# A change to a kernel

A Trainium2 kernel in raw Bass. Each change is traced through the code before it is run; then its result is given, and at the end why.

## The inputs

From the reference program:

~~~python
kernel_name = 'mk_xattn_ffn_d1_seqx_r4_7ee2a3'
~~~

The reference program's inputs, by name, type and shape:

~~~text
x: float32 [8, 512, 256]
ctx_1024: float32 [8, 64, 256]
mask_Bx1xSxS2_ik1: int32 [8, 1, 512, 64]
L0_xattn_WQ: float32 [256, 256]
L0_xattn_bQ: float32 [256]
L0_xattn_WK: float32 [256, 256]
L0_xattn_bK: float32 [256]
L0_xattn_WV: float32 [256, 256]
L0_xattn_bV: float32 [256]
L0_xattn_WO: float32 [256, 256]
L0_xattn_bO: float32 [256]
L0_ffn_gate_w: float32 [2, 256]
L0_ffn_w1: float32 [2, 256, 1024]
L0_ffn_b1: float32 [2, 1024]
L0_ffn_w2: float32 [2, 1024, 256]
L0_ffn_b2: float32 [2, 256]
L0_ffn_sw1: float32 [256, 1024]
L0_ffn_sb1: float32 [1024]
L0_ffn_sw2: float32 [1024, 256]
L0_ffn_sb2: float32 [256]
~~~

## The kernel

This version passes the check below. Parts that the changes do not touch are left out, as marked.

~~~python
import concourse.bass as bass
from concourse import mybir
# ... lines 3 to 8 stand in the diff
AX = mybir.AxisListType
P = 128
def attention_and_routed_ffn(nc, x, ctx, mask, WQ, bQ, WK, bK, WV, bV, WO, bO,
                             gate_w, w1, b1, w2, b2, sw1, sb1, sw2, sb2, out):
    B, S, C = x.shape
    KEYS = ctx.shape[1]
    H, D = 16, 16
    E, HID = w1.shape[0], w1.shape[3]
    KC = C // P
    TB = S // P
    NT = B * TB
    HC = HID // P
# ... lines 21 to 23 left out
    ROW = C + 1
# ... lines 25 to 39 left out
    with es:
        def sb(name, shape, dt=F32):
            return es.enter_context(nc.sbuf_tensor(name, shape, dt))
        def sem(name):
            return es.enter_context(nc.semaphore(name))
        X = sb("X", [P, NT, C])
# ... lines 46 to 52 left out
        xh = sb("xh", [P, TB, C])
        xT = sb("xT", [P, KC, S])
# ... lines 55 to 57 left out
        Zn = sb("Zn", [P, TB, C])
        ZT = xT
        row = sb("row", [P, TB, ROW])
        stage1 = sb("stage1", [P, KC, HID])
        stage2 = sb("stage2", [P, HC, C])
        a1h = sb("a1h", [P, KC, HID], F32R)
        a1l = sb("a1l", [P, KC, HID], F32R)
        a2h = sb("a2h", [P, HC, C], F32R)
        a2l = sb("a2l", [P, HC, C], F32R)
        x2h = sb("x2h", [P, KC, S], F32R)
        x2l = sb("x2l", [P, KC, S], F32R)
        hf = sb("hf", [P, 2, S])
        hh = sb("hh", [P, HC, S], F32R)
        hl = sb("hl", [P, HC, S], F32R)
# ... lines 72 to 81 left out
        gw_b = sb("gw_b", [P, E, C])
        crow = sb("crow", [P, E, C])
        crow_cur = sb("crow_cur", [P, C])
        bq_c = sb("bq_c", [P, KC])
        bk_c = sb("bk_c", [P, KC])
        b1_c = sb("b1_c", [P, E, HC])
# ... lines 88 to 95 stand in the diff
        tok_f = sb("tok_f", [P, NT])
        tok_r = sb("tok_r", [P, NT])
        tile_i = sb("tile_i", [P, ROUTED], I32)
        tile_f = sb("tile_f", [P, ROUTED])
# ... lines 100 to 103 left out
        stA, stB = sb("stA", [P, TB, 6]), sb("stB", [P, TB, 6])
        mvA, mvB = sb("mvA", [P, TB, 2]), sb("mvB", [P, TB, 2])
        rsA, rsB = sb("rsA", [P, TB]), sb("rsB", [P, TB])
        rv, rt = sb("rv", [P, TB]), sb("rt", [P, TB])
# ... lines 108 to 115 stand in the diff
        ids = sb("ids", [P, TB], I32)
        ps = es.enter_context(nc.psum_tensor("ps", [P, 8, 512], F32))
        U = [ps[:, 0, :], ps[:, 1, :]]
        Sb = ps[:, 2:4, :]
        A = [ps[:, 4, :], ps[:, 5, :]]
# ... lines 121 to 128 stand in the diff
            t_ctx t_k t_v t_const t_T1 t_q t_s t_PT t_z t_ZT t_wo t_rank t_T2 t_up t_down""".split()
        s = {n: sem(n) for n in names}
        def halves(bank):
            return bank.rearrange("p (j c) -> p j c", c=C)
        rbc = [hf[:, :, :].rearrange("p a n -> p (a n)").rearrange("p (c m) -> p c m", m=P),
               row[:, :, :].rearrange("p a n -> p (a n)")[:, 0:HC * P].rearrange("p (c m) -> p c m", m=P)]
        w2e = X[:, NT // 2:NT, :].rearrange("p (e j) c -> p e j c", e=E)
        block = es.enter_context(nc.Block())
        @block.sync
        def _(sp):
# ... lines 139 to 144 left out
            sp.dma_start(w2e, w2.rearrange("e p j c -> p e j c")).then_inc(s["d_w2e"], 16)
# ... lines 146 to 152 left out
            sp.wait_ge(s["p_fill"], 2)
            sp.dma_start(sorted_rows.rearrange("(p r) c -> p r c", p=P),
                         fill[:, :].unsqueeze(1).broadcast_to([P, SLOTS // P, ROW])).then_inc(s["d_fill"], 16)
            sp.wait_ge(s["t_const"], 2)
# ... lines 157 to 163 left out
            def routed_in(t):
                e = sp.value_load(exp_i[0:1, bass.ds(t, 1)], min_val=0, max_val=E - 1)
# ... lines 166 to 169 left out
                sp.wait_ge(s["p_ids"], t + 1)
# ... lines 171 to 174 left out
                sp.wait_ge(s["p_rgc"], t + 1)
                sp.dma_start(crow_cur[:], crow[:, bass.ds(e, 1), :].rearrange("p e c -> p (e c)")).then_inc(s["d_crow"], 16)
            with sp.Fori(0, B - 1) as b:
# ... lines 178 to 182 left out
            with sp.Fori(1, ROUTED) as t:
# ... lines 184 to 187 left out
        def _(pool):
            g = nc.gpsimd
            g.memset(ones[:], 1.0).then_inc(s["p_ident"], 1)
            g.memset(dmask[:], 1.0).then_inc(s["p_ident"], 1)
            pool.wait_ge(s["p_ident"], 2)
            g.affine_select(out=ident[:], in_=ones[:], compare_op=ALU.is_equal, fill=0.0, base=0,
                            pattern=[[-1, P]], channel_multiplier=1).then_inc(s["p_ident"], 1)
            g.affine_select(out=tri[:], in_=ones[:], compare_op=ALU.is_gt, fill=0.0, base=0,
                            pattern=[[1, P]], channel_multiplier=-1).then_inc(s["p_ident"], 1)
            pool.wait_ge(s["p_ident"], 4)
            for r in range(2):
                g.affine_select(out=dmask[64 * r:64 * r + 64, :], in_=dmask[64 * r:64 * r + 64, :], compare_op=ALU.is_ge,
                                fill=0.0, base=0, pattern=[[-D, 4]], channel_multiplier=1).then_inc(s["p_dmask"], 1)
            pool.wait_ge(s["p_dmask"], 2)
            for r in range(2):
                g.affine_select(out=dmask[64 * r:64 * r + 64, :], in_=dmask[64 * r:64 * r + 64, :], compare_op=ALU.is_ge,
                                fill=0.0, base=D - 1, pattern=[[D, 4]], channel_multiplier=-1).then_inc(s["p_dmask"], 1)
            pool.wait_ge(s["p_dmask"], 4)
            g.memset(vblk[:], 0.0).then_inc(s["p_vz"], 1)
            pool.wait_ge(s["p_vz"], 1)
            vv = vblk[:, :, :].rearrange("p b (r w) -> p b r w", w=ZW)
            g.memset(vv[0:KEYS, :, :, D:D + 1], 1.0).then_inc(s["p_vz"], 1)
            g.memset(vv[KEYS:P, :, :, ZW - 1:ZW], 1.0).then_inc(s["p_vz"], 1)
            pool.wait_ge(s["p_vz"], 3)
            pool.wait_ge(s["d_mask"], 16)
            g.tensor_scalar(cap[:], cap[:, :, :].bitcast(I32), 0.0, -2e30, ALU.is_equal, ALU.mult).then_inc(s["p_cap0"], 1)
            pool.wait_ge(s["p_cap0"], 1)
            g.tensor_scalar(cap[:], cap[:], 1e30, MASKED, ALU.add, ALU.max).then_inc(s["p_cap"], 1)
            g.iota(tok_i[:], pattern=[[S, B], [1, TB]], base=0, channel_multiplier=TB).then_inc(s["p_tabs"], 1)
            g.iota(ord_i[:], pattern=[[P, NT]], base=0, channel_multiplier=1).then_inc(s["p_tabs"], 1)
            g.iota(tile_i[:], pattern=[[S, ROUTED]], base=0, channel_multiplier=0).then_inc(s["p_tabs"], 1)
            g.memset(sel[:], 0.0).then_inc(s["p_sel0"], 1)
            g.memset(R[:], 0.0).then_inc(s["p_sel0"], 1)
            g.memset(fill[:, 0:C], 0.0).then_inc(s["p_fill"], 1)
            g.memset(fill[:, C:ROW].bitcast(I32), NOBODY).then_inc(s["p_fill"], 1)
            def keys_of(b):
                pool.wait_ge(s["v_kT"], 2)
                pool.wait_ge(s["p_dmask"], 4)
                pool.wait_ge(s["v_vb"], 16)
                pool.wait_ge(s["p_vz"], 3)
                pool.wait_ge(s["d_x"], b * 16 + 16)
                pool.wait_ge(s["d_vec"], 7 * 16)
                pool.wait_ge(s["v_xh"], b + 1)
                g.tensor_tensor(X[:, bass.ds(b * TB, TB), :], X[:, bass.ds(b * TB, TB), :],
                                bo_b[:, :].unsqueeze(1).broadcast_to([P, TB, C]), ALU.add).then_inc(s["p_xb"], 1)
            def keys_build(b, first):
# ... lines 234 to 236 left out
                g.tensor_tensor(kblk[:], kT[:, :, bass.ds(b * KEYS, KEYS)].unsqueeze(2).broadcast_to([P, KC, 4, KEYS]),
                                dmask[:, :].unsqueeze(1).unsqueeze(3).broadcast_to([P, KC, 4, KEYS]),
                                ALU.mult).then_inc(s["p_kb"], 1)
                g.tensor_copy(vcur[:], vblk[:, bass.ds(b, 1), :].rearrange("p b w -> p (b w)")).then_inc(s["p_kb"], 1)
            def subtract_max(b, i):
                pool.wait_ge(s["v_max"], b * 4 + i + 1)
# ... lines 243 to 251 stand in the diff
                pool.wait_ge(s["d_fill"], 16)
                pool.wait_ge(s["p_rowid"], f + 1)
                pool.wait_ge(s["v_slot"], f + 1)
                for j in range(TB):
                    g.indirect_dma_start(out=sorted_rows, out_offset=bass.IndirectOffsetOnAxis(ap=slot_i[:, j:j + 1], axis=0),
                                         in_=row[:, j, :], in_offset=None).then_inc(s["d_scat"], 16)
                pool.wait_ge(s["d_scat"], f * 64 + 64)
            def attention(b, first):
# ... lines 260 to 281 stand in the diff
            pool.wait_ge(s["p_vz"], 3)
            attention(0, True)
# ... lines 284 to 291 stand in the diff
            g.memset(rg[:, 2:4, :], 0.0).then_inc(s["p_rgc"], 1)
            pool.wait_ge(s["p_ids"], 1)
            with pool.Fori(0, ROUTED) as t:
                pool.compute_val(t * 16 + 16)
                pool.wait_ge(s["d_xg"], 16)
                pool.wait_ge(s["d_xg"], t * 16 + 16)
                g.tensor_copy(ids[:], xg[:, :, C].bitcast(I32)).then_inc(s["p_ids"], 1)
                pool.compute_val(t + 2)
                pool.wait_ge(s["d_res"], 16 * B)
                pool.wait_ge(s["p_ids"], t + 2)
                for j in range(TB):
                    g.indirect_dma_start(out=rg[:, j, :], out_offset=None, in_=resid,
                                         in_offset=bass.IndirectOffsetOnAxis(ap=ids[:, j:j + 1], axis=0),
                                         bounds_check=N - 1, oob_is_err=False).then_inc(s["d_rg"], 16)
# ... lines 306 to 313 stand in the diff
                    pool.wait_ge(s["v_y"], t * 4 + (4 * B + j + 1))
                    g.indirect_dma_start(out=outf, out_offset=bass.IndirectOffsetOnAxis(ap=ids[:, j:j + 1], axis=0),
                                         in_=rg[:, j, :], in_offset=None,
                                         bounds_check=N - 1, oob_is_err=False).then_inc(s["d_out"], 16)
                pool.wait_ge(s["d_out"], t * 64 + 64)
        @block.scalar
        def _(act):
# ... lines 321 to 326 left out
            act.dma_start(gw_b[:], gate_w.partition_broadcast(P)).then_inc(s["d_vec"], 16)
            act.dma_start(crow[:], b2.partition_broadcast(P)).then_inc(s["d_vec"], 16)
            act.dma_start(crow_cur[:], sb2.partition_broadcast(P)).then_inc(s["d_vec"], 16)
            act.dma_start(b1_cur[:], sb1).then_inc(s["d_b1"], 16)
# ... lines 331 to 337 stand in the diff
                    a.activation(qT[:, m, :], A[m], ACT.Identity, bias=bq_c[:, m:m + 1]).then_inc(s["a_qT"], 1)
            def expo(b, i):
                act.wait_ge(s["p_sub"], b * 4 + i + 1)
                a.activation(SC[:, i % 2, :], SC[:, i % 2, :], ACT.Exp).then_inc(s["a_exp"], 1)
            def probs_T(b, i):
                for hlf in range(2):
                    act.wait_ge(s["t_PT"], b * 8 + 2 * i + hlf + 1)
                    if i > 0 and hlf == 0:
                        act.wait_ge(s["t_z"], b * 4 + i)
                    a.activation(PT[:, 4 * hlf:4 * hlf + 4, :].rearrange("p a n -> p (a n)"), A[hlf], ACT.Copy).then_inc(s["a_PT"], 1)
            def z_T(b):
                for k in range(KC):
                    act.wait_ge(s["t_ZT"], b * 2 + k + 1)
                    a.activation(ZT[:, k, :], A[k], ACT.Copy).then_inc(s["a_ZT"], 1)
            def ffn_in_high(f):
                for k in range(KC):
                    act.wait_ge(s["t_T2"], f * 2 + k + 1)
                    a.activation(x2h[:, k, :], A[k], ACT.Copy).then_inc(s["a_x2h"], 1)
# ... lines 356 to 403 stand in the diff
            act.wait_ge(s["d_stage1"], 32)
            a.activation(a1h[:], stage1[:], ACT.Copy).then_inc(s["a_w1h"], 1)
            def routed(t, last):
                f = t + B
                ffn_in_high(f)
                act.wait_ge(s["d_b1"], t * 16 + 32)
                for c in range(HC):
                    hidden(f, c)
                    if c == 2:
                        act.wait_ge(s["d_stage2"], t * 16 + 32)
                        act.wait_ge(s["t_down"], f * 4)
                        a.activation(a2h[:], stage2[:], ACT.Copy).then_inc(s["a_w2h"], 1)
                if not last:
                    act.wait_ge(s["d_stage1"], t * 16 + 48)
                    a.activation(a1h[:], stage1[:], ACT.Copy).then_inc(s["a_w1h"], 1)
            with act.Fori(0, ROUTED - 1) as t:
# ... lines 420 to 422 left out
        def _(dve):
            v = nc.vector
            def inverse_root(b, mv, rs, done):
                v.tensor_scalar(rv[:], mv[:, :, 1], EPS, None, ALU.add).then_inc(done, 1)
                dve.wait_ge(done, b * RSTEPS + 1)
                v.tensor_scalar(rs[:, :].bitcast(I32), rv[:, :].bitcast(I32), -0.5, float(0x5F3759DF),
                                ALU.mult, ALU.add).then_inc(done, 1)
                dve.wait_ge(done, b * RSTEPS + 2)
                for k in range(NEWTON):
                    v.tensor_tensor(rt[:], rs[:], rs[:], ALU.mult).then_inc(done, 1)
                    dve.wait_ge(done, b * RSTEPS + 3 * k + 3)
                    v.scalar_tensor_tensor(out=rt[:], in0=rt[:], scalar=-0.5, in1=rv[:], op0=ALU.mult, op1=ALU.mult).then_inc(done, 1)
                    dve.wait_ge(done, b * RSTEPS + 3 * k + 4)
                    v.scalar_tensor_tensor(out=rs[:], in0=rt[:], scalar=1.5, in1=rs[:], op0=ALU.add, op1=ALU.mult).then_inc(done, 1)
                    dve.wait_ge(done, b * RSTEPS + 3 * k + 5)
            def norm1(b):
# ... lines 439 to 442 left out
                last.then_inc(s["v_st1"], 1)
                dve.compute_val(b + 1)
                dve.wait_ge(s["v_st1"], 1)
                dve.wait_ge(s["v_st1"], b + 1)
                for i in range(TB):
                    last = v.bn_aggr(mvA[:, i, :], stA[:, i, :])
                last.then_inc(s["v_mv1"], 1)
                dve.wait_ge(s["v_mv1"], b + 1)
                inverse_root(b, mvA, rsA, s["v_rs1"])
                if not isinstance(b, int) or b > 0:
                    dve.wait_ge(s["t_T1"], b * 2)
                for i in range(TB):
                    last = v.tensor_scalar(xh[:, i, :], X[:, bass.ds(b * TB + i, 1), :].rearrange("p a c -> p (a c)"),
                                           mvA[:, i, 0:1], rsA[:, i:i + 1], ALU.subtract, ALU.mult)
                last.then_inc(s["v_xh"], 1)
            def masked_max(b, i, first):
                dve.wait_ge(s["t_s"], b * 4 + i + 1)
                if i >= 2:
                    dve.wait_ge(s["t_PT"], b * 8 + 2 * i - 2)
                elif not first:
                    dve.wait_ge(s["t_PT"], b * 8 - 4 + 2 * i)
                sc = SC[:, i % 2, :].rearrange("p (h k) -> p h k", k=KEYS)
                v.tensor_tensor(sc, Sb.rearrange("p s (h k) -> p (s h) k", k=KEYS),
                                cap[:, bass.ds(b * TB + i, 1), :].broadcast_to([P, H, KEYS]), ALU.min).then_inc(s["v_min"], 1)
                dve.wait_ge(s["v_min"], b * 4 + i + 1)
                v.tensor_reduce(mx[:, i % 2, :], sc, AX.X, ALU.max).then_inc(s["v_max"], 1)
            def normalise(b, i):
                dve.wait_ge(s["t_z"], b * 4 + i + 1)
                z = Zb[i % 2][:, 0:H * (D + 1)].rearrange("p (h w) -> p h w", w=D + 1)
                v.reciprocal(rec[:, i % 2, :], z[:, :, D]).then_inc(s["v_rec"], 1)
                dve.wait_ge(s["v_rec"], b * 4 + i + 1)
                v.tensor_tensor(Zn[:, i, :].rearrange("p (h d) -> p h d", d=D), z[:, :, 0:D],
                                rec[:, i % 2, :].unsqueeze(2).broadcast_to([P, H, D]), ALU.mult).then_inc(s["v_zn"], 1)
            def attended(b):
                dve.wait_ge(s["p_xb"], b + 1)
                for h in range(2):
                    dve.wait_ge(s["t_wo"], b * 2 + h + 1)
                    xs = X[:, bass.ds(b * TB + 2 * h, 2), :]
                    v.tensor_tensor(xs, halves(A[h]), xs, ALU.add).then_inc(s["v_x1"], 1)
            def norm2(b, first):
                dve.wait_ge(s["v_x1"], 2)
                dve.wait_ge(s["v_x1"], b * 2 + 2)
# ... lines 485 to 494 left out
                inverse_root(b, mvB, rsB, s["v_rs2"])
                if not first:
                    dve.wait_ge(s["d_scat"], b * 64)
                    dve.wait_ge(s["t_T2"], b * 2)
# ... lines 499 to 515 stand in the diff
                r = Zb[1][:, 0:TB]
                v.scalar_tensor_tensor(out=slotA[:], in0=r, scalar=-1.0, in1=tok_f[:, bass.ds(f * TB, TB)],
                                       op0=ALU.mult, op1=ALU.add).then_inc(s["v_sa"], 1)
                v.tensor_tensor(slotB[:], sel[:, 0:TB], tok_r[:, bass.ds(f * TB, TB)], ALU.mult).then_inc(s["v_sb"], 1)
                v.tensor_reduce(rsum[:], sel[:, 0:TB], AX.X, ALU.add).then_inc(s["v_rsum"], 1)
                dve.wait_ge(s["v_sa"], f + 1)
# ... lines 522 to 535 stand in the diff
                v.tensor_tensor(xs, U[d % 2][:, 0:C], xs, ALU.add).then_inc(s["v_y"], 1)
            def split_low(w):
                if w == 1:
                    v.tensor_tensor(a1l[:], stage1[:], a1h[:, :, :].bitcast(F32), ALU.subtract).then_inc(s["v_w1l"], 1)
                else:
                    v.tensor_tensor(a2l[:], stage2[:], a2h[:, :, :].bitcast(F32), ALU.subtract).then_inc(s["v_w2l"], 1)
# ... lines 542 to 579 stand in the diff
                for d in range(2):
                    last = v.tensor_copy(ctxT2[:, k, :, d, :], src)
                last.then_inc(s["v_ctxT"], 1)
            norm1(0)
            dve.wait_ge(s["d_vec"], 8 * 16)
            for m in range(KC):
                dve.wait_ge(s["t_k"], m + 1)
                v.tensor_scalar(kT[:, m, :], Zb[m], bk_c[:, m:m + 1], 0.25, ALU.add, ALU.mult).then_inc(s["v_kT"], 1)
            dve.wait_ge(s["p_vz"], 3)
            vb = vblk[:, :, :].rearrange("p b (r o w) -> p b r o w", o=2, w=D + 1)
            vbank = [U[0], U[1], Sb[:, 0, :], Sb[:, 1, :]]
            for b in range(B):
# ... lines 592 to 594 left out
                for o in range(2):
                    q = slice(64 * o, 64 * o + 64)
                    v.tensor_tensor(vb[q, b, :, o, 0:D], src[q, :, o, :], bias[q, :, o, :], ALU.add).then_inc(s["v_vb"], 1)
            v.tensor_scalar(rb1[:], b1_c[:], 0.0, None, ALU.max).then_inc(s["v_rb1"], 1)
            dve.wait_ge(s["p_tabs"], 3)
            v.tensor_copy(tok_f[:], ord_i[:]).then_inc(s["v_tok"], 1)
            v.tensor_copy(tile_f[:], tile_i[:])
            dve.wait_ge(s["v_tok"], 1)
            v.tensor_scalar(tok_r[:], tok_f[:], -1.0, float(SLOTS - 1), ALU.mult, ALU.add).then_inc(s["v_tokr"], 1)
            v.tensor_tensor(crow_cur[:], crow_cur[:], crow[:, 0, :], ALU.add).then_inc(s["v_cvec"], 1)
            dve.wait_ge(s["v_cvec"], 1)
            v.tensor_tensor(crow_cur[:], crow_cur[:], crow[:, 1, :], ALU.add).then_inc(s["v_cvec"], 1)
            dve.wait_ge(s["v_cvec"], 2)
            dve.wait_ge(s["v_tokr"], 1)
            dve.wait_ge(s["p_cap"], 1)
            dve.wait_ge(s["p_sel0"], 2)
            attention(0, True, False)
            for e in range(E):
                dve.wait_ge(s["t_const"], e + 1)
                v.tensor_tensor(crow[:, 1 - e, :], U[e][:, 0:C], crow_cur[:], ALU.add).then_inc(s["v_crow"], 1)
            dve.wait_ge(s["a_w1h"], 1)
            split_low(1)
            dve.wait_ge(s["a_w2h"], 1)
            split_low(2)
# ... lines 619 to 633 stand in the diff
            for d in range(TB):
                shared_out(B - 1, d)
# ... lines 636 to 642 stand in the diff
                if not last:
                    dve.wait_ge(s["a_w1h"], t + 3)
                    split_low(1)
                    ffn_in_low(f + 1)
                dve.wait_ge(s["p_rgc"], t + 2)
                for d in range(TB):
                    dve.wait_ge(s["t_down"], f * 4 + d + 1)
                    v.tensor_tensor(rg[:, d, :], U[d % 2][:, 0:C], rg[:, d, :], ALU.add).then_inc(s["v_y"], 1)
            with dve.Fori(0, ROUTED - 1) as t:
                routed(t, False)
            routed(ROUTED - 1, True)
# ... lines 654 to 666 stand in the diff
                    pe.wait_ge(s["a_xT"], b * 2 + 2)
                    for k in range(KC):
                        last = T.matmul(A[m], wq[:, k, P * m:P * m + P], xT[:, k, :], start=(k == 0), stop=(k == KC - 1))
                    last.then_inc(s["t_q"], 1)
            def scores(b, i, first):
                if i == 0:
                    pe.wait_ge(s["a_qT"], b * 2 + 2)
                    pe.wait_ge(s["p_kb"], b * 2 + 2)
                    if not first:
                        pe.wait_ge(s["v_min"], b * 4)
                else:
                    pe.wait_ge(s["v_min"], b * 4 + i)
                for k in range(KC):
                    for st in range(2):
                        q = slice(64 * st, 64 * st + 64)
                        last = T.matmul(Sb[:, st, C * k:C * k + C], qT[q, k, P * i:P * i + P],
                                        kblk[q, k, :, :].rearrange("p j n -> p (j n)"), start=True, stop=True)
                last.then_inc(s["t_s"], 1)
            def probs_T(b, i, first):
                pe.wait_ge(s["a_exp"], b * 4 + i + 1)
                if i > 0:
                    pe.wait_ge(s["a_PT"], b * 8 + 2 * i)
                elif not first:
                    pe.wait_ge(s["v_x2l"], b * 2)
                for hlf in range(2):
                    for j in range(4):
                        q = 4 * hlf + j
                        last = T.transpose(A[hlf][:, P * j:P * j + P], SC[:, i % 2, P * q:P * q + P], ident[:])
                    last.then_inc(s["t_PT"], 1)
            def values(b, i, first):
                pe.wait_ge(s["a_PT"], b * 8 + 2 * i + 2)
                if i >= 2:
                    pe.wait_ge(s["v_zn"], b * 4 + i - 1)
                elif not first:
                    pe.wait_ge(s["v_zn"], b * 4 - 1 + i)
                    pe.wait_ge(s["v_slot"], b)
                for st in range(2):
                    for k in range(KC):
                        for jj in range(2):
                            q = (st * 2 + k) * 2 + jj
                            r = 4 * k + 2 * st + jj
                            last = T.matmul(Zb[i % 2][:, ZW * r:ZW * r + ZW], PT[:, q, :], vcur[:, ZW * r:ZW * r + ZW],
                                            start=True, stop=True)
                last.then_inc(s["t_z"], 1)
            def z_T(b):
                pe.wait_ge(s["v_zn"], b * 4 + 4)
                pe.wait_ge(s["a_PT"], b * 8 + 8)
                for k in range(KC):
                    for i in range(TB):
                        last = T.transpose(A[k][:, P * i:P * i + P], Zn[:, i, P * k:P * k + P], ident[:])
                    last.then_inc(s["t_ZT"], 1)
            def project_out(b):
                pe.wait_ge(s["a_ZT"], b * 2 + 2)
                for h in range(2):
                    for j in range(2):
                        i = 2 * h + j
                        for k in range(KC):
                            last = T.matmul(A[h][:, C * j:C * j + C], ZT[:, k, P * i:P * i + P], wo[:, k, :],
                                            start=(k == 0), stop=(k == KC - 1))
                    last.then_inc(s["t_wo"], 1)
            def rank(f):
                pe.wait_ge(s["v_sel"], f + 1)
# ... lines 729 to 736 stand in the diff
            def ffn_in_T(f, src):
                for k in range(KC):
                    for i in range(TB):
                        last = T.transpose(A[k][:, P * i:P * i + P], src[:, i, P * k:P * k + P], ident[:])
                    last.then_inc(s["t_T2"], 1)
            def shared_in_T(f):
                pe.wait_ge(s["v_row"], f * 4 + 4)
                pe.wait_ge(s["a_qT"], f * 2 + 4)
                ffn_in_T(f, row)
            def up(f, c, routed=False):
                if c == 0:
                    pe.wait_ge(s["v_x2l"], f * 2 + 2)
                if c < 2 and routed:
                    pe.wait_ge(s["v_y"], f * 4 - 1 + c)
                if c >= 2:
                    pe.wait_ge(s["a_hf"], f * 8 + c - 1)
                n = 0
                for k in range(KC):
                    for w, xx in ((a1h, x2h), (a1h, x2l), (a1l, x2h)):
                        last = T.matmul(U[c % 2], w[:, k, P * c:P * c + P], xx[:, k, :], start=(n == 0), stop=(n == 3 * KC - 1))
                        n += 1
# ... lines 758 to 764 stand in the diff
                    pe.wait_ge(s["v_y"], f * 4 + d - 1)
                n = 0
                for c in range(HC):
                    for hid, w in ((hh, a2h), (hh, a2l), (hl, a2h)):
# ... lines 769 to 823 stand in the diff
            pe.wait_ge(s["d_ctx"], 16)
            for k in range(KC):
                for j in range(TB):
                    last = T.transpose(A[k][:, P * j:P * j + P], ctx_nat[:, j, P * k:P * k + P], ident[:])
                last.then_inc(s["t_ctx"], 1)
            pe.wait_ge(s["d_wk"], 16)
            for m in range(KC):
                pe.wait_ge(s["v_ctxT"], 2)
                for k in range(KC):
                    last = T.matmul(Zb[m].rearrange("p (b n) -> p b n", n=KEYS), wk[:, k, P * m:P * m + P], ctxT2[:, k, :, 0, :],
# ... lines 834 to 836 left out
            vbank = [U[0], U[1], Sb[:, 0, :], Sb[:, 1, :]]
            for b in range(B):
                for k in range(KC):
                    last = T.matmul(vbank[b // 2][:, (b % 2) * C:(b % 2) * C + C], ctxT2[:, k, b, :, :].rearrange("p d n -> p (d n)"),
                                    wv[:, k, :], start=(k == 0), stop=(k == KC - 1))
                if b % 2 == 1:
# ... lines 843 to 854 stand in the diff
            pe.wait_ge(s["v_x1"], f * 2 + 2)
            ffn_in_T(f, row)
            for c in range(HC):
                up(f, c)
            pe.wait_ge(s["d_xg"], 16)
            pe.wait_ge(s["v_x2l"], f * 2 + 2)
            ffn_in_T(B, xg)
            for d in range(TB):
                down(f, d)
            def routed(t, last):
                f = t + B
                pe.wait_ge(s["v_w1l"], t + 2)
                for c in range(HC):
                    up(f, c, True)
                if not last:
                    pe.wait_ge(s["d_xg"], t * 16 + 32)
                    pe.wait_ge(s["v_x2l"], f * 2 + 2)
                    ffn_in_T(f + 1, xg)
                pe.wait_ge(s["v_w2l"], t + 2)
                for d in range(TB):
                    down(f, d)
            with pe.Fori(0, ROUTED - 1) as t:
# ... lines 877 to 882 left out
def _laid_out(name, a):
# ... lines 884 to 888 left out
    if short in ("bQ", "bK", "sb1"):
        return a.reshape(-1, P).T
# ... lines 891 to 911 left out
~~~

## The check

Each version is built for the chip and then run in the instruction-level simulator with its race detector on. The run must end, and the outputs must be finite and agree with the reference within bounds. A version can fail by a data race, a semaphore race, a deadlock, NaN or inf, wrong values, a read of memory that it has not written, or a refusal by the build. The simulator fills memory that was never written with NaN and refuses most reads of bytes that still belong to an earlier tile.

## Change 1, to the kernel above

~~~diff
--- before.py
+++ after.py
@@ -3,6 +3,7 @@
 from contextlib import ExitStack
 F32 = mybir.dt.float32
 F32R = mybir.dt.float32r
+BF16 = mybir.dt.bfloat16
 I32 = mybir.dt.int32
 ALU = mybir.AluOpType
 ACT = mybir.ActivationFunctionType
@@ -88,8 +89,8 @@
         b1_cur = sb("b1_cur", [P, HC])
         rb1 = sb("rb1", [P, E, HC])
         ident = sb("ident", [P, P])
-        tri = sb("tri", [P, P])
-        ones = sb("ones", [P, P])
+        tri = sb("tri", [P, P], BF16)
+        ones = sb("ones", [P, P], BF16)
         dmask = sb("dmask", [P, 4])
         tok_i = sb("tok_i", [P, NT], I32)
         ord_i = sb("ord_i", [P, NT], I32)
@@ -108,8 +109,8 @@
         mx = sb("mx", [P, 2, H])
         rec = sb("rec", [P, 2, H])
         gsc = sb("gsc", [P, TB, E])
-        sel = sb("sel", [P, TB + 1])
-        R = sb("R", [P, 1])
+        sel = sb("sel", [P, TB + 1], BF16)
+        R = sb("R", [P, TB + 1], BF16)
         rsum = sb("rsum", [P, 1])
         slotA, slotB = sb("slotA", [P, TB]), sb("slotB", [P, TB])
         slot_i = sb("slot_i", [P, TB], I32)
@@ -121,8 +122,8 @@
         Zb = [ps[:, 6, :], ps[:, 7, :]]
         names = """d_x d_ctx d_wk d_wv d_wq d_wo d_mask d_vec d_w2e d_stage1 d_stage2 d_b1 d_fill d_res
             d_scat d_xg d_rg d_crow d_out
-            p_ident p_dmask p_tabs p_cap0 p_cap p_fill p_vz p_kb p_xb p_sub p_rowid p_hl p_ids p_rgc p_sel0
-            v_ctxT v_kT v_vb v_tok v_tokr v_cvec v_rb1 v_crow0 v_crow v_st1 v_mv1 v_rs1 v_xh v_min v_max v_x2l v_hh
+            p_ident p_dmask p_tabs p_cap0 p_cap p_fill p_vz p_kb p_xb p_sub p_rowid p_ids p_rgc p_sel0
+            v_ctxT v_kT v_vb v_tok v_tokr v_cvec v_rb1 v_crow0 v_crow v_st1 v_mv1 v_rs1 v_xh v_min v_max v_x2l v_hh v_hl
             v_rec v_zn v_y v_x1 v_st2 v_mv2 v_rs2 v_row v_gate v_sel v_sa v_sb v_slot v_rsum v_R v_n0 v_exp
             v_expi v_w1l v_w2l v_rbx
             a_rbc a_xT a_qT a_exp a_PT a_ZT a_x2h a_hf a_w1h a_w2h
@@ -243,9 +244,6 @@
                 sc = SC[:, i % 2, :].rearrange("p (h k) -> p h k", k=KEYS)
                 g.tensor_tensor(sc, sc, mx[:, i % 2, :].unsqueeze(2).broadcast_to([P, H, KEYS]),
                                 ALU.subtract).then_inc(s["p_sub"], 1)
-            def hidden_low(f, c):
-                pool.wait_ge(s["v_hh"], f * 8 + c + 1)
-                g.tensor_tensor(hl[:, c, :], hf[:, c % 2, :], hh[:, c, :].bitcast(F32), ALU.subtract).then_inc(s["p_hl"], 1)
             def scatter(f):
                 pool.wait_ge(s["v_row"], f * 4 + 4)
                 g.tensor_copy(row[:, :, C].bitcast(I32), tok_i[:, bass.ds(f * TB, TB)]).then_inc(s["p_rowid"], 1)
@@ -260,22 +258,11 @@
                 keys_build(b, first)
                 keys_of(b)
                 subtract_max(b, 0)
+                subtract_max(b, 1)
                 if not first:
                     scatter(b - 1)
-                    hidden_low(b - 1, 0)
-                    hidden_low(b - 1, 1)
-                subtract_max(b, 1)
-                if not first:
-                    hidden_low(b - 1, 2)
-                    hidden_low(b - 1, 3)
-                    hidden_low(b - 1, 4)
                 subtract_max(b, 2)
-                if not first:
-                    hidden_low(b - 1, 5)
-                    hidden_low(b - 1, 6)
                 subtract_max(b, 3)
-                if not first:
-                    hidden_low(b - 1, 7)
             pool.wait_ge(s["v_kT"], 2)
             pool.wait_ge(s["p_dmask"], 4)
             pool.wait_ge(s["v_vb"], 16)
@@ -284,8 +271,6 @@
             with pool.Fori(1, B) as b:
                 attention(b, False)
             scatter(B - 1)
-            for c in range(HC):
-                hidden_low(B - 1, c)
             pool.wait_ge(s["t_ctx"], 2)
             pool.wait_ge(s["t_v"], 4)
             g.memset(rg[:, 0:2, :], 0.0).then_inc(s["p_ids"], 1)
@@ -306,8 +291,6 @@
                 pool.wait_ge(s["d_rg"], t * 64 + 64)
                 pool.wait_ge(s["d_crow"], t * 16 + 16)
                 g.tensor_tensor(rg, rg, crow_cur[:, :].unsqueeze(1).broadcast_to([P, TB, C]), ALU.add).then_inc(s["p_rgc"], 1)
-                for c in range(HC):
-                    hidden_low(t + B, c)
                 for j in range(TB):
                     pool.compute_val(t * 4 + (4 * B + j + 1))
                     pool.wait_ge(s["v_y"], 4 * B)
@@ -331,7 +314,8 @@
             def queries_T(b):
                 for k in range(KC):
                     act.wait_ge(s["t_T1"], b * 2 + k + 1)
-                    a.activation(xT[:, k, :], A[k], ACT.Copy).then_inc(s["a_xT"], 1)
+                    act.wait_ge(s["t_wo"], b * 2)
+                    a.activation(xT[:, k, :], Sb[:, k, :], ACT.Copy).then_inc(s["a_xT"], 1)
             def project_q(b):
                 for m in range(KC):
                     act.wait_ge(s["t_q"], b * 2 + m + 1)
@@ -356,48 +340,52 @@
             def hidden(f, c):
                 act.wait_ge(s["t_up"], f * 8 + c + 1)
                 if c >= 2:
-                    act.wait_ge(s["p_hl"], f * 8 + c - 1)
+                    act.wait_ge(s["v_hl"], f * 8 + c - 1)
                 a.activation(hf[:, c % 2, :], U[c % 2], ACT.Relu, bias=b1_cur[:, c:c + 1]).then_inc(s["a_hf"], 1)
-            def attention(b, first):
-                queries_T(b)
+            def attention(b, first, last):
                 project_q(b)
                 if not first:
-                    ffn_in_high(b - 1)
+                    f = b - 1
+                    ffn_in_high(f)
+                    hidden(f, 0)
                 expo(b, 0)
                 if not first:
-                    hidden(b - 1, 0)
-                    hidden(b - 1, 1)
-                    hidden(b - 1, 2)
+                    hidden(f, 1)
+                    hidden(f, 2)
+                probs_T(b, 0)
                 expo(b, 1)
                 if not first:
-                    hidden(b - 1, 3)
-                probs_T(b, 0)
-                if not first:
-                    hidden(b - 1, 4)
+                    hidden(f, 3)
+                    hidden(f, 4)
                 expo(b, 2)
-                if not first:
-                    hidden(b - 1, 5)
                 probs_T(b, 1)
                 if not first:
-                    hidden(b - 1, 6)
-                    hidden(b - 1, 7)
+                    hidden(f, 5)
+                probs_T(b, 2)
                 expo(b, 3)
-                probs_T(b, 2)
+                if not first:
+                    hidden(f, 6)
+                    hidden(f, 7)
                 probs_T(b, 3)
                 z_T(b)
+                if not last:
+                    queries_T(b + 1)
             act.wait_ge(s["d_vec"], 8 * 16)
             act.wait_ge(s["v_rb1"], 1)
             for e in range(E):
                 a.activation(rbc[e], rb1[:, e, :].unsqueeze(2).broadcast_to([P, HC, P]), ACT.Copy).then_inc(s["a_rbc"], 1)
-            attention_first = True
-            attention(0, attention_first)
+            for k in range(KC):
+                act.wait_ge(s["t_T1"], k + 1)
+                a.activation(xT[:, k, :], Sb[:, k, :], ACT.Copy).then_inc(s["a_xT"], 1)
+            attention(0, True, False)
             act.wait_ge(s["d_stage1"], 16)
             a.activation(a1h[:], stage1[:], ACT.Copy).then_inc(s["a_w1h"], 1)
             act.wait_ge(s["d_stage2"], 16)
             a.activation(a2h[:], stage2[:], ACT.Copy).then_inc(s["a_w2h"], 1)
             act.wait_ge(s["d_b1"], 16)
-            with act.Fori(1, B) as b:
-                attention(b, False)
+            with act.Fori(1, B - 1) as b:
+                attention(b, False, False)
+            attention(B - 1, False, True)
             ffn_in_high(B - 1)
             for c in range(HC):
                 hidden(B - 1, c)
@@ -499,17 +487,15 @@
                 for i in range(TB):
                     v.tensor_scalar(row[:, i, 0:C], X[:, bass.ds(b * TB + i, 1), :].rearrange("p a c -> p (a c)"),
                                     mvB[:, i, 0:1], rsB[:, i:i + 1], ALU.subtract, ALU.mult).then_inc(s["v_row"], 1)
-            def gate(b, first):
+            def gate(b, e):
                 dve.wait_ge(s["v_row"], b * 4 + 4)
-                for e in range(E):
-                    for i in range(TB):
-                        if e > 0:
-                            dve.wait_ge(s["v_gate"], b * 8 + i + 1)
-                        v.tensor_tensor_reduce(out=Zn[:, i, :], in0=row[:, i, 0:C], in1=gw_b[:, e, :], scale=1.0, scalar=0.0,
-                                               op0=ALU.mult, op1=ALU.add, accum_out=gsc[:, i, e:e + 1]).then_inc(s["v_gate"], 1)
+                for i in range(TB):
+                    if e > 0:
+                        dve.wait_ge(s["v_gate"], b * 8 + i + 1)
+                    v.tensor_tensor_reduce(out=Zn[:, i, :], in0=row[:, i, 0:C], in1=gw_b[:, e, :], scale=1.0, scalar=0.0,
+                                           op0=ALU.mult, op1=ALU.add, accum_out=gsc[:, i, e:e + 1]).then_inc(s["v_gate"], 1)
+            def choose(b):
                 dve.wait_ge(s["v_gate"], b * 8 + 8)
-                if not first:
-                    dve.wait_ge(s["t_rank"], b)
                 v.tensor_tensor(sel[:, 0:TB], gsc[:, :, 1], gsc[:, :, 0], ALU.is_gt).then_inc(s["v_sel"], 1)
             def slots(f):
                 dve.wait_ge(s["t_rank"], f + 1)
@@ -522,14 +508,16 @@
                 dve.wait_ge(s["v_sb"], f + 1)
                 v.tensor_tensor(slot_i[:], slotA[:], slotB[:], ALU.add).then_inc(s["v_slot"], 1)
                 dve.wait_ge(s["v_rsum"], f + 1)
-                v.tensor_tensor(R[:], R[:], rsum[:], ALU.add).then_inc(s["v_R"], 1)
+                v.tensor_tensor(R[:], R[:], rsum[:, :].broadcast_to([P, TB + 1]), ALU.add).then_inc(s["v_R"], 1)
             def ffn_in_low(f):
                 for k in range(KC):
                     dve.wait_ge(s["a_x2h"], f * 2 + k + 1)
                     v.tensor_tensor(x2l[:, k, :], A[k], x2h[:, k, :].bitcast(F32), ALU.subtract).then_inc(s["v_x2l"], 1)
-            def hidden_high(f, c, first=False):
+            def hidden_split(f, c):
                 dve.wait_ge(s["a_hf"], f * 8 + c + 1)
                 v.tensor_copy(hh[:, c, :], hf[:, c % 2, :]).then_inc(s["v_hh"], 1)
+                dve.wait_ge(s["v_hh"], f * 8 + c + 1)
+                v.tensor_tensor(hl[:, c, :], hf[:, c % 2, :], hh[:, c, :].bitcast(F32), ALU.subtract).then_inc(s["v_hl"], 1)
             def shared_out(f, d):
                 dve.wait_ge(s["t_down"], f * 4 + d + 1)
                 xs = X[:, bass.ds(f * TB + d, 1), :].rearrange("p a c -> p (a c)")
@@ -542,38 +530,42 @@
             def attention(b, first, last):
                 masked_max(b, 0, first)
                 if not first:
-                    slots(b - 1)
-                    ffn_in_low(b - 1)
-                    hidden_high(b - 1, 0)
-                    hidden_high(b - 1, 1)
+                    f = b - 1
+                    ffn_in_low(f)
                 masked_max(b, 1, first)
                 if not first:
-                    for c in (2, 3, 4):
-                        hidden_high(b - 1, c)
+                    gate(f, 0)
+                    hidden_split(f, 0)
+                    gate(f, 1)
+                    hidden_split(f, 1)
+                    choose(f)
+                    hidden_split(f, 2)
+                masked_max(b, 2, first)
+                if not first:
+                    slots(f)
                 normalise(b, 0)
-                masked_max(b, 2, first)
-                if not first:
-                    hidden_high(b - 1, 5)
+                if not first:
+                    hidden_split(f, 3)
+                    hidden_split(f, 4)
+                masked_max(b, 3, first)
+                if not first:
+                    hidden_split(f, 5)
                 normalise(b, 1)
-                if not first:
-                    hidden_high(b - 1, 6)
-                masked_max(b, 3, first)
-                if not first:
-                    hidden_high(b - 1, 7)
-                normalise(b, 2)
-                if not first:
-                    shared_out(b - 1, 0)
                 if not last:
                     norm1(b + 1)
+                if not first:
+                    hidden_split(f, 6)
+                    hidden_split(f, 7)
+                normalise(b, 2)
                 normalise(b, 3)
                 if not first:
-                    shared_out(b - 1, 1)
-                    shared_out(b - 1, 2)
+                    shared_out(f, 0)
+                    shared_out(f, 1)
+                    shared_out(f, 2)
                 attended(b)
                 if not first:
-                    shared_out(b - 1, 3)
+                    shared_out(f, 3)
                 norm2(b, first)
-                gate(b, first)
             for k in range(KC):
                 dve.wait_ge(s["t_ctx"], k + 1)
                 src = A[k].rearrange("p (b n) -> p b n", n=KEYS)
@@ -619,15 +611,18 @@
             with dve.Fori(1, B - 1) as b:
                 attention(b, False, False)
             attention(B - 1, False, True)
+            ffn_in_low(B - 1)
+            gate(B - 1, 0)
+            gate(B - 1, 1)
+            choose(B - 1)
             slots(B - 1)
             v.tensor_scalar(n0[:], Zb[1][:, TB:TB + 1], -1.0, float(N), ALU.mult, ALU.add).then_inc(s["v_n0"], 1)
             dve.wait_ge(s["v_n0"], 1)
             v.tensor_scalar(exp_f[:], tile_f[:], n0[:, 0:1], None, ALU.is_ge).then_inc(s["v_exp"], 1)
             dve.wait_ge(s["v_exp"], 1)
             v.tensor_copy(exp_i[:], exp_f[:]).then_inc(s["v_expi"], 1)
-            ffn_in_low(B - 1)
             for c in range(HC):
-                hidden_high(B - 1, c)
+                hidden_split(B - 1, c)
             dve.wait_ge(s["a_w1h"], 2)
             split_low(1)
             ffn_in_low(B)
@@ -636,7 +631,7 @@
             def routed(t, last):
                 f = t + B
                 for c in range(HC):
-                    hidden_high(f, c)
+                    hidden_split(f, c)
                     if c == 2:
                         dve.wait_ge(s["a_w2h"], t + 2)
                         split_low(2)
@@ -654,13 +649,11 @@
         @block.tensor
         def _(pe):
             T = nc.tensor
-            def transposed_queries(b, first):
+            def transposed_queries(b):
                 pe.wait_ge(s["v_xh"], b + 1)
-                if not first:
-                    pe.wait_ge(s["v_x1"], b * 2)
                 for k in range(KC):
                     for i in range(TB):
-                        last = T.transpose(A[k][:, P * i:P * i + P], xh[:, i, P * k:P * k + P], ident[:])
+                        last = T.transpose(Sb[:, k, P * i:P * i + P], xh[:, i, P * k:P * k + P], ident[:])
                     last.then_inc(s["t_T1"], 1)
             def project_q(b):
                 for m in range(KC):
@@ -729,8 +722,7 @@
                 pe.wait_ge(s["v_zn"], f * 4 + 4)
                 o = Zb[1]
                 T.matmul(o[:, 0:TB + 1], tri[:], sel[:], start=True, stop=False)
-                for j in range(TB + 1):
-                    T.matmul(o[:, j:j + 1], ones[:], R[:], start=False, stop=False)
+                T.matmul(o[:, 0:TB + 1], ones[:], R[:], start=False, stop=False)
                 for j in range(1, TB + 1):
                     last = T.matmul(o[:, j:TB + 1], ones[:], sel[:, 0:TB + 1 - j], start=False, stop=(j == TB))
                 last.then_inc(s["t_rank"], 1)
@@ -758,7 +750,7 @@
                 last.then_inc(s["t_up"], 1)
             def down(f, d):
                 if d == 0:
-                    pe.wait_ge(s["p_hl"], f * 8 + 8)
+                    pe.wait_ge(s["v_hl"], f * 8 + 8)
                 if d < 2:
                     pe.wait_ge(s["a_hf"], f * 8 + 7 + d)
                 else:
@@ -769,55 +761,58 @@
                         last = T.matmul(U[d % 2][:, 0:C], hid[:, c, P * d:P * d + P], w[:, c, :], start=(n == 0), stop=(n == 3 * HC - 1))
                         n += 1
                 last.then_inc(s["t_down"], 1)
-            def attention(b, first):
-                transposed_queries(b, first)
+            def attention(b, first, last):
+                if not first:
+                    pe.wait_ge(s["v_x1"], b * 2)
                 project_q(b)
                 scores(b, 0, first)
-                f = b - 1
+                if not first:
+                    f = b - 1
+                    shared_in_T(f)
+                scores(b, 1, first)
+                if not first:
+                    for c in range(3):
+                        up(f, c)
+                probs_T(b, 0, first)
+                scores(b, 2, first)
                 if not first:
                     rank(f)
-                    shared_in_T(f)
-                    up(f, 0)
-                    up(f, 1)
-                scores(b, 1, first)
-                if not first:
-                    up(f, 2)
                     up(f, 3)
-                probs_T(b, 0, first)
+                values(b, 0, first)
                 if not first:
                     up(f, 4)
-                values(b, 0, first)
-                scores(b, 2, first)
+                probs_T(b, 1, first)
+                scores(b, 3, first)
                 if not first:
                     up(f, 5)
-                probs_T(b, 1, first)
+                values(b, 1, first)
+                probs_T(b, 2, first)
                 if not first:
                     up(f, 6)
-                values(b, 1, first)
-                scores(b, 3, first)
-                if not first:
                     up(f, 7)
-                probs_T(b, 2, first)
-                if not first:
-                    down(f, 0)
                 values(b, 2, first)
                 if first:
                     pe.wait_ge(s["d_w2e"], 16)
                     pe.wait_ge(s["a_rbc"], 2)
                     for e in range(E):
                         for c in range(HC):
-                            last = T.matmul(U[e][:, 0:C], rbc[e][:, c, :], w2e[:, e, c, :], start=(c == 0), stop=(c == HC - 1))
-                        last.then_inc(s["t_const"], 1)
+                            last_mm = T.matmul(U[e][:, 0:C], rbc[e][:, c, :], w2e[:, e, c, :], start=(c == 0), stop=(c == HC - 1))
+                        last_mm.then_inc(s["t_const"], 1)
                 probs_T(b, 3, first)
                 if not first:
+                    down(f, 0)
+                values(b, 3, first)
+                if not first:
                     down(f, 1)
-                values(b, 3, first)
                 z_T(b)
                 if not first:
                     down(f, 2)
                 if first:
                     pe.wait_ge(s["d_wo"], 16)
                 project_out(b)
+                if not last:
+                    pe.wait_ge(s["v_min"], b * 4 + 4)
+                    transposed_queries(b + 1)
                 if not first:
                     down(f, 3)
             pe.wait_ge(s["p_ident"], 4)
@@ -843,12 +838,14 @@
                     last.then_inc(s["t_v"], 1)
             pe.wait_ge(s["d_wq"], 16)
             pe.wait_ge(s["v_vb"], 16)
-            attention(0, True)
+            transposed_queries(0)
+            attention(0, True, False)
             pe.wait_ge(s["v_w1l"], 1)
             pe.wait_ge(s["v_w2l"], 1)
             pe.wait_ge(s["v_crow"], 2)
-            with pe.Fori(1, B) as b:
-                attention(b, False)
+            with pe.Fori(1, B - 1) as b:
+                attention(b, False, False)
+            attention(B - 1, False, True)
             f = B - 1
             rank(f)
             pe.wait_ge(s["v_row"], f * 4 + 4)
~~~

### Trace

1. Hunks in order.
 - `BF16` is added. `tri`, `ones`, `sel` and `R` become BF16, and `R` grows to [P, TB+1].
 - Semaphore `p_hl` becomes `v_hl`.
 - Pool loses `hidden_low`, and `scatter` moves behind `subtract_max(b, 1)`.
 - ACT: `queries_T` reads `Sb` (banks 2, 3), waits on `t_wo` and runs one block ahead. `hidden` waits on `v_hl`. The order in `attention` is new and the last trip is peeled.
 - DVE: `gate` is split into `gate(b, e)` and `choose(b)`, which move to the next block. `hidden_split` writes `hh` and `hl`. `R` takes a broadcast add. The tail gets `ffn_in_low`, two gates, `choose`, then `slots`.
 - PE: query transposes write `Sb` one block ahead. `rank` uses one matmul for R. `down` waits on `v_hl`. `attention` is reordered and peeled. The tail lines are otherwise unchanged.

2. Are the BF16 values exact? `sel` holds 0 or 1. `R` holds a per-partition count that rises by at most TB = 4 per block (the vv bank table and `v_vb` 16 imply B = 8), so at most 32, exact in bf16. Products accumulate in fp32 PSUM, and `rsum` stays fp32. Both operands of every rank matmul are BF16. The first has `start=True` over columns 0:5, and the R matmul adds over those same five columns. R is zeroed whole by `g.memset(R[:], 0.0)`, and DVE waits on `p_sel0` 2. The values hold.

3. Is `sel` overwritten while `rank(f-1)` reads it, now that `dve.wait_ge(s["t_rank"], b)` is gone? `slots(f-1)` waits on `t_rank` f on the same DVE queue before `choose(f)` comes up. Closed by that line. R is likewise written only after `slots` has waited on `t_rank` f+1.

4. Who else uses `Sb`? `transposed_queries(0)` follows `pe.wait_ge(s["v_vb"], 16)`, so the V banks have been drained. For b+1, PE waits on `v_min` b*4+4, the fourth read of block b. `scores(b+1, 0)` comes behind `project_q`, which waits on `a_xT` (b+1)*2+2, so ACT has read both banks. `a_xT` counts 2 before block 0, then 4 after `queries_T(1)`, which fits.

5. `xT` is also `ZT`. `queries_T(b+1)` waits on `t_wo` (b+1)*2, which is met after `project_out(b)`, the last reader of ZT. For `xh`, `norm1(b+1)` waits on `t_T1` (b+1)*2, the transposes of block b. Both are ordered.

6. Bank A: PE waits on `v_x1` b*2 ahead of `project_q`. `shared_in_T(f)` waits on `a_qT` f*2+4, and `probs_T(b, 0)` waits on `v_x2l` b*2, which DVE raises after `a_x2h`. No overlap between engines remains.

7. Bank 7: `rank(f)` waits on `v_zn` f*4+4. `values(b, 0)` and `values(b, 1)` wait on `v_slot` b. The gate scratch `Zn` is written after `attended(f)` saw `t_wo`, later than `z_T(f)` on PE. Ordered.

8. Middle trip, b = 2, f = 1, for a cycle.
 - `scores(2,1)` needs `v_min` 9, from `masked_max(2,0)`. `up(1,0)` needs `v_x2l` 4, from `ffn_in_low(1)`, which needs `a_x2h` 3 and 4. ACT gets `t_T2` 3 and 4 from `shared_in_T(1)`, and that needs only `v_row` 8 and `a_qT` 6.
 - `rank(1)` stands after `scores(2,2)` and needs `v_sel` 2. DVE reaches `choose(1)` after `a_hf` 9 and 10. Those need `up(1,0)` and `up(1,1)`, both issued by PE before `rank`.
 - `slots(1)` needs `t_rank` 2. `values(2,0)` needs `v_slot` 2. Later, `hidden(1,3..7)`, splits 3 to 7 and `up` 3 to 7 each wait on an earlier chunk. `down(1,0)` needs `v_hl` 16, met by split 7 ahead of `normalise(2,2)`.
 - The loop body runs through. It relies on PE issuing `shared_in_T(f)` before `rank(f)`.

9. Does that reliance hold in the tail? After `attention(B - 1, False, True)`, DVE runs:
 `ffn_in_low(B - 1)`, `gate(B - 1, 0)`, `gate(B - 1, 1)`, `choose(B - 1)`, `slots(B - 1)`.
 PE runs `f = B - 1`, `rank(f)`, the waits on `v_row` and `v_x1`, and then `ffn_in_T(f, row)`. Here `rank` comes first.

10. Counts with B = 8.
 - PE at `rank(7)` waits `pe.wait_ge(s["v_sel"], f + 1)`, i.e. 8. `choose` ran for f = 0..6 inside the blocks, so `v_sel` is 7. The eighth comes only from `choose(7)`.
 - DVE at `ffn_in_low(7)` waits on `a_x2h` 7*2+0+1 = 15. Blocks 1..7 ran `ffn_in_high(0..6)`, giving 14.
 - ACT at `ffn_in_high(7)` waits on `t_T2` 15. PE has raised it by `shared_in_T(0..6)`, giving 14. The fifteenth comes from `ffn_in_T(7, row)`, behind `rank(7)` on the PE queue.

11. Could any other instruction supply one of the three? `t_T2` is incremented only in `ffn_in_T`, `a_x2h` only in `ffn_in_high`, `v_sel` only in `choose`. The other calls, `ffn_in_T(B, xg)`, and `ffn_in_T(f + 1, xg)` and `ffn_in_high` in `routed`, stand later on the same queues. PE may pull weight loads ahead, but the Trainium skill (TensorE page) keeps matmuls in program order, and a blocked wait holds them anyway. Before the change, `gate(b, first)` ended each DVE block, so `v_sel` reached 8 before the tail and `rank` could start. The cycle is PE on DVE, DVE on ACT, ACT on PE.

12. Remaining places, briefly. Routed `down` waits on `v_hl` f*8+8, fed by `hidden_split(f, c)` for every c. `hf` reuse is held by `v_hl` f*8+c-1 for c >= 2, and `hh` reuse by DVE's earlier wait on `t_down`. No race was found ahead of the tail. The aliases in left-out lines cannot be read.

13. Weighing: bank and buffer reuse closes in every place traced, and the new dtypes look legal. The three-engine cycle at f = B-1 is met on every schedule, before any routed output can be written. The forecast is that the run stops with PE waiting on `v_sel`, DVE on `a_x2h` and ACT on `t_T2`.

Verdict before the run: it deadlocks (chance of passing: 3 in 100).

### Result

The version deadlocked.

~~~text
DeadlockException: Deadlock detected!
simulate(): machine quiescent with 19 timeline(s) still parked — deadlock:
  core 0 I-104: parked on SemWait { wait: SyncWait { sync_type: semaphore, id: 168, ant_name: Some("v_expi"), wait_mode: sem_ge_imm, wait_value: Some(1), wait_reg: None }, receive_overhead_ns: 0 }
  core 0 I-1639: parked on SemWait { wait: SyncWait { sync_type: semaphore, id: 178, ant_name: Some("a_x2h"), wait_mode: sem_ge_imm, wait_value: Some(15), wait_reg: None }, receive_overhead_ns: 7 }
  core 0 I-2749: parked on SemWait { wait: SyncWait { sync_type: semaphore, id: 160, ant_name: Some("v_sel"), wait_mode: sem_ge_imm, wait_value: Some(8), wait_reg: None }, receive_overhead_ns: 12 }
  core 0 I-357: parked on SemWait { wait: SyncWait { sync_type: semaphore, id: 163, ant_name: Some("v_slot"), wait_mode: sem_ge_imm, wait_value: Some(8), wait_reg: None }, receive_overhead_ns: 8 }
[cut]
~~~

## Trying a fix

Steps 9 to 11 found this fault: the shown lines park on `v_sel` 8 and `a_x2h` 15, the cycle's PE and DVE waits. `v_slot` 8 and `v_expi` 1 follow downstream; the rest is cut. The tail's PE order must match the loop's: transposes before `rank`.

~~~diff
--- before.py
+++ after.py
@@ -848,8 +848,8 @@
             attention(B - 1, False, True)
             f = B - 1
-            rank(f)
             pe.wait_ge(s["v_row"], f * 4 + 4)
             pe.wait_ge(s["v_x1"], f * 2 + 2)
             ffn_in_T(f, row)
+            rank(f)
             for c in range(HC):
                 up(f, c)
~~~

`ffn_in_T(f, row)` needs only `v_row` 32 and `v_x1` 16, both raised in the last block. It gives `t_T2` 16, ACT gives `a_x2h` 16, and DVE reaches `choose(7)`, so `rank(7)` gets `v_sel` 8. No count changes, and `rank` writes bank 7 while the transposes write banks 4 and 5. The remaining risk is a race or a second wait in the routed tail, hidden until now; none shows in the printed lines. Chance of passing: 88 in 100.

The patched version passed the check.

The run confirms that the reordered tail meets the check; it was not run on a chip. The patch cures the fault and keeps every part of the change. Only the early place of `rank(7)`, ahead of the eight tail transposes, is given up. "must match the loop's" is false: on DVE, `ffn_in_low(B - 1)` could instead move behind `slots(B - 1)`, which no run tested.

## Why change 1 failed

Each engine runs its own instruction stream and synchronises with the others only through semaphores, as the Trainium skill (overview page) states. A wait therefore holds back whatever stands behind it on its own queue, and a chip would hang as well; not run. Before the change, `gate(b, first)` closed each DVE block with the comparison for that same block, so PE's tail could open with `rank(f)`.

The trace in hindsight. The forecast of the trace was right. Steps 9 to 11 decided it: they set PE's tail order against DVE's and counted each of the three semaphores one short.

Step 8 has one false clause: "splits 3 to 7 and `up` 3 to 7 each wait on an earlier chunk". A split waits on its own chunk, `a_hf` f*8 + c + 1, so split 3 with f = 1 waits for 12, raised by `hidden(1, 3)`. The absence of a cycle in the loop still holds. Step 2 also misnames the bank table, which is `vbank`; `vv` is Pool's view of `vblk`. The count B = 8 is unaffected.

The patched version shows that the BF16 tables and the `Sb` reuse, found sound in steps 2 and 4, meet the check together with the rest of the change. Step 12 leaves aliases in left-out lines open.

To carry over. When work is moved from the end of one software-pipelined block into the next, compare the peeled tail of every engine with the new order in the loop body, and count each semaphore for the last block as the tail finds it.
